# A change to a kernel

A Trainium2 kernel in Tile for eight cores. Each change is traced through the code before it is run; then its result is given, and at the end why.

## The inputs

From the reference program:

~~~python
kernel_name = 'mk_flamingo_gated_d1_seqx_r4_14b053'
~~~

The reference program's inputs, by name, type and shape, before any split over the cores:

~~~text
x: bfloat16 [32, 100, 256]
ctx_1024: bfloat16 [32, 361, 256]
g_xattn: bfloat16 [1]
g_ffn: bfloat16 [1]
L0_xattn_Wq: bfloat16 [256, 256]
L0_xattn_bq: bfloat16 [256]
L0_xattn_Wk: bfloat16 [256, 256]
L0_xattn_bk: bfloat16 [256]
L0_xattn_Wv: bfloat16 [256, 256]
L0_xattn_bv: bfloat16 [256]
L0_xattn_Wo: bfloat16 [256, 256]
L0_xattn_bo: bfloat16 [256]
L0_ffn_gate_weight: bfloat16 [8, 256]
L0_ffn_gate_bias: bfloat16 [8]
L0_ffn_up_weights: bfloat16 [8, 128, 256]
L0_ffn_down_weights: bfloat16 [8, 256, 128]
L0_ffn_shared_up_weight: bfloat16 [512, 256]
L0_ffn_shared_down_weight: bfloat16 [256, 512]
~~~

## The kernel

This version passes the check below.

~~~python
import numpy as np
import ml_dtypes
import concourse.tile as tile
from concourse import bass, mybir
BF = mybir.dt.bfloat16
F32 = mybir.dt.float32
ACT = mybir.ActivationFunctionType
ALU = mybir.AluOpType
AX = mybir.AxisListType
EIGHT = ("core_a", "core_b", "hbm")
GROUPS = [list(range(8))]
NB, SQ, SK, D, H = 4, 100, 361, 256, 16
KT = ((0, 121), (121, 120), (241, 120))
TT = ((0, 96), (96, 96), (192, 96), (288, 112))
def input_shard_spec():
    return {
        "x": (EIGHT, None, None),
        "ctx_1024": (EIGHT, None, None),
        "L0_ffn_up_weights": (EIGHT, None, None),
        "L0_ffn_down_weights": (EIGHT, None, None),
        "L0_ffn_shared_up_weight": (("core_a", "core_b"), "hbm"),
        "L0_ffn_shared_down_weight": ("hbm", ("core_a", "core_b")),
    }
def kernel(tc, ins, outs):
    nc = tc.nc
    out = outs[0].rearrange("b s d -> (b s) d").rearrange("(r t) d -> r t d", r=8)
    x = ins["x"].rearrange("b s d -> (b s) d")
    ctx = ins["ctx_1024"].rearrange("b s d -> (b s) d")
    ident_np = np.eye(128, dtype=np.float32).astype(ml_dtypes.bfloat16)
    p32 = np.arange(128) % 32
    mask_np = np.stack([(p32 < 16) * 0.25, (p32 >= 16) * 0.25], 1).astype(np.float32)
    ident_d = nc.inline_tensor(ident_np, name="ident_c")
    mask_d = nc.inline_tensor(mask_np, name="mask_c")
    with (
        tc.sbuf_pool(name="const", bufs=1) as cp,
        tc.sbuf_pool(name="work", bufs=2) as wp,
        tc.sbuf_pool(name="pp", bufs=4) as ppool,
        tc.psum_pool(name="scp", bufs=3) as scp,
        tc.psum_pool(name="avp", bufs=1) as avp,
        tc.psum_pool(name="gpp", bufs=4) as gpp,
    ):
        def gp(shape, dt=F32):
            return gpp.tile(shape, dt, name="gp", tag="gp")
        nc.scalar.preload_act_table_set("natural_log_exp_and_others")
        xall = cp.tile([128, 4, D], BF, name="xall")
        cg = [cp.tile([128, 3, D], BF, name=f"ctx{g}") for g in range(4)]
        wk, wq, wv, wo = (cp.tile([128, 2, D], BF, name=n) for n in ("wk", "wq", "wv", "wo"))
        ident = cp.tile([128, 128], BF, name="ident")
        mask = cp.tile([128, 2], F32, name="mask")
        bqk = cp.tile([128, 4], BF, name="bqk")
        gts = cp.tile([128, 2], BF, name="gts")
        gbias = cp.tile([128, 8], BF, name="gbias")
        wup = cp.tile([128, D], BF, name="wup")
        wdn = cp.tile([128, 2, 128], BF, name="wdn")
        wsu = cp.tile([128, 128], BF, name="wsu")
        wsd = cp.tile([128, 128], BF, name="wsd")
        gw = cp.tile([8, D], BF, name="gw")
        bvp = cp.tile([128, 2], BF, name="bvp")
        bor = cp.tile([1, D], BF, name="bor")
        def ctx_load(eng, g):
            if g < 3:
                eng.dma_start(out=cg[g][:], in_=ctx[g * 384:(g + 1) * 384, :].rearrange("(t p) d -> p t d", p=128))
            else:
                eng.dma_start(out=cg[3][:, 0:2, :], in_=ctx[1152:1408, :].rearrange("(t p) d -> p t d", p=128))
                eng.dma_start(out=cg[3][0:36, 2, :], in_=ctx[1408:1444, :])
        def w_load(eng, t, name):
            eng.dma_start(out=t[:], in_=ins[name].rearrange("(k p) d -> p k d", p=128))
        nc.sync.dma_start(out=xall[:96, 0:3, :], in_=x[0:288, :].rearrange("(t p) d -> p t d", p=96))
        nc.scalar.dma_start(out=ident[:], in_=ident_d[:, :])
        nc.sync.dma_start(out=xall[:112, 3, :], in_=x[288:400, :])
        ctx_load(nc.sync, 0)
        nc.scalar.dma_start(out=mask[:], in_=mask_d[:, :])
        w_load(nc.sync, wk, "L0_xattn_Wk")
        nc.scalar.dma_start(out=bqk[:, 0:2], in_=ins["L0_xattn_bq"].rearrange("(k p) -> p k", p=128))
        nc.scalar.dma_start(out=bqk[:, 2:4], in_=ins["L0_xattn_bk"].rearrange("(k p) -> p k", p=128))
        w_load(nc.sync, wq, "L0_xattn_Wq")
        w_load(nc.sync, wv, "L0_xattn_Wv")
        ctx_load(nc.sync, 1)
        nc.sync.dma_start(out=wup[:], in_=ins["L0_ffn_up_weights"].rearrange("e i h -> (e i) h"))
        nc.sync.dma_start(out=wdn[:], in_=ins["L0_ffn_down_weights"].rearrange("e (k p) i -> p (e k) i", p=128))
        nc.sync.dma_start(out=wsu[:], in_=ins["L0_ffn_shared_up_weight"][:, :])
        nc.sync.dma_start(out=wsd[:], in_=ins["L0_ffn_shared_down_weight"][:, :])
        ctx_load(nc.sync, 2)
        ctx_load(nc.sync, 3)
        for u in range(2):
            for c in range(2):
                r0 = c * 128 + u * 64
                nc.sync.dma_start(out=wo[c * 64:c * 64 + 64, u, :], in_=ins["L0_xattn_Wo"][r0:r0 + 64, :])
                nc.sync.dma_start(out=bvp[c * 64:c * 64 + 64, u:u + 1], in_=ins["L0_xattn_bv"][r0:r0 + 64][:, None])
        nc.sync.dma_start(out=bor[:], in_=ins["L0_xattn_bo"][None, :])
        nc.sync.dma_start(out=gts[:, 0:1], in_=ins["g_xattn"][None, :].to_broadcast([128, 1]))
        nc.sync.dma_start(out=gts[:, 1:2], in_=ins["g_ffn"][None, :].to_broadcast([128, 1]))
        nc.sync.dma_start(out=gbias[:], in_=ins["L0_ffn_gate_bias"][None, :].to_broadcast([128, 8]))
        nc.sync.dma_start(out=gw[:], in_=ins["L0_ffn_gate_weight"][:, :])
        ones = cp.tile([128, 2, 32], BF, name="ones")
        nc.vector.memset(ones[:], 0.0)
        nc.vector.memset(ones[:, 0, 0:16], 1.0)
        nc.vector.memset(ones[:, 1, 16:32], 1.0)
        onerow = cp.tile([1, 128], BF, name="onerow")
        nc.vector.memset(onerow[:], 1.0)
        vz = cp.tile([128, 12, 8, 64], BF, name="vz")
        vzu = vz[:].rearrange("p a h e -> p (a h e)").bitcast(mybir.dt.uint32)
        nc.vector.memset(vzu[:, 0:1536], 0)
        nc.gpsimd.memset(vzu[:, 1536:3072], 0)
        epst = cp.tile([128, 1], F32, name="epst")
        nc.vector.memset(epst[:], 1e-5)
        sent = cp.tile([128, 4, 32], F32, name="sent")
        nc.gpsimd.memset(sent[:], 3.0e38)
        sfp = cp.tile([128, 4, 2, 8], F32, name="sfp")
        nc.gpsimd.memset(sfp[:], -3.0e38)
        tg = cp.tile([128, 2], F32, name="tg")
        nc.scalar.activation(tg[:], gts[:], ACT.Exp, scale=2.0)
        nc.vector.tensor_scalar(out=tg[:], in0=tg[:], scalar1=1.0, scalar2=None, op0=ALU.add)
        nc.vector.reciprocal(tg[:], tg[:])
        nc.vector.tensor_scalar(out=tg[:], in0=tg[:], scalar1=-2.0, scalar2=1.0, op0=ALU.mult, op1=ALU.add)
        bm = cp.tile([128, 2, 2], F32, name="bm")
        for c in range(2):
            nc.vector.tensor_scalar(out=bm[:, c, :], in0=mask[:], scalar1=bqk[:, c:c + 1], scalar2=None, op0=ALU.mult)
        def layernorm(src, n, dst):
            st = wp.tile([128, 6], F32, name="st", bufs=4)
            mv = wp.tile([128, 2], F32, name="mv", bufs=4)
            rs = wp.tile([128, 1], F32, name="rs", bufs=4)
            nc.vector.bn_stats(out=st[:n], in_=src)
            nc.vector.bn_aggr(out=mv[:n], in_=st[:n])
            nc.scalar.activation(rs[:n], mv[:n, 1:2], ACT.Ln, bias=epst[:n])
            nc.scalar.activation(rs[:n], rs[:n], ACT.Exp, scale=-0.5)
            nc.vector.tensor_scalar(out=dst, in0=src, scalar1=mv[:n, 0:1], scalar2=rs[:n], op0=ALU.subtract, op1=ALU.mult)
        xnT = cp.tile([128, 2, 400], BF, name="xnT")
        for i, (t0, n) in enumerate(TT):
            xn = wp.tile([128, D], BF, name="xn")
            layernorm(xall[:n, i, :], n, xn[:n])
            ps = gp([128, 2, 128], BF)
            for k in range(2):
                nc.tensor.transpose(ps[:, k, 0:n], xn[:n, k * 128:(k + 1) * 128], ident[:n, :n])
            nc.vector.tensor_copy(xnT[:, :, t0:t0 + n], ps[:, :, 0:n])
        qb = cp.tile([128, 2, 2, 400], BF, name="qb")
        for c in range(2):
            ps = gp([128, 400])
            for k in range(2):
                nc.tensor.matmul(ps[:], wq[:, k, c * 128:(c + 1) * 128], xnT[:, k, :], start=k == 0, stop=k == 1)
            for ab in range(2):
                nc.scalar.activation(qb[:, c, ab, :], ps[:], ACT.Identity, bias=bm[:, c, ab:ab + 1], scale=mask[:, ab:ab + 1])
        ctxT = cp.tile([128, 2, 1444], BF, name="ctxT")
        def ctx_group(g):
            w = 384 if g < 3 else 292
            ps = gp([128, 2, 384], BF)
            for t in range(3):
                n = min(128, w - t * 128)
                for k in range(2):
                    nc.tensor.transpose(ps[:, k, t * 128:t * 128 + n], cg[g][:n, t, k * 128:(k + 1) * 128], ident[:n, :n])
            nc.vector.tensor_copy(ctxT[:, :, g * 384:g * 384 + w], ps[:, :, 0:w])
        kT = cp.tile([128, 2, 1444], BF, name="kT")
        def kproj(b):
            for c in range(2):
                ps = gp([128, SK])
                for k in range(2):
                    nc.tensor.matmul(ps[:], wk[:, k, c * 128:(c + 1) * 128], ctxT[:, k, b * SK:(b + 1) * SK], start=k == 0, stop=k == 1)
                nc.vector.tensor_scalar(out=kT[:, c, b * SK:(b + 1) * SK], in0=ps[:], scalar1=bqk[:, 2 + c:3 + c], scalar2=None, op0=ALU.add)
        def vproj(b):
            for js in ((0,), (1, 2)):
                ps = gp([128, len(js), D])
                for jj, j in enumerate(js):
                    k0, kn = KT[j]
                    for k in range(2):
                        nc.tensor.matmul(ps[:kn, jj, :], ctxT[:, k, b * SK + k0:b * SK + k0 + kn], wv[:, k, :], start=k == 0, stop=k == 1)
                kn = KT[js[0]][1]
                src = ps[:kn].rearrange("p j (h a d) -> p (j h) a d", h=8, a=2)
                dst = vz[:kn, b * 3 + js[0]:b * 3 + js[0] + len(js)].rearrange("p j h e -> p (j h) e")
                base = dst[:, :, 0:16]
                dst4 = bass.AP(tensor=base.tensor, offset=base.offset, ap=[base.ap[0], base.ap[1], [48, 2], base.ap[2]])
                nc.vector.tensor_copy(dst4, src)
        attnT = cp.tile([128, 2, 400], BF, name="attnT")
        def attention(b):
            av = avp.tile([128, 512], F32, name="av")
            for j, (k0, kn) in enumerate(KT):
                for r4 in range(4):
                    u, i = r4 // 2, r4 % 2
                    sc = scp.tile([128, 512], F32, name="sc")
                    r = 32 * r4
                    for c in range(2):
                        nc.tensor.matmul(
                            sc[:kn, c * 200:(c + 1) * 200],
                            kT[r:r + 32, c, b * SK + k0:b * SK + k0 + kn],
                            qb[r:r + 32, c, :, b * SQ:(b + 1) * SQ],
                            start=True, stop=True)
                    if i == 0:
                        p = ppool.tile([128, 2, 400], BF, name="p")
                    nc.scalar.activation(p[:kn, i], sc[:kn, 0:400], ACT.Exp)
                    if i == 0:
                        continue
                    for z in range(2):
                        for ab in range(2):
                            for c in range(2):
                                for i in range(2):
                                    q = 32 * (2 * c + i)
                                    o = av[q:q + 32, z * 256 + u * 100:z * 256 + u * 100 + 100]
                                    w = vz[:kn, b * 3 + j, c * 4 + 2 * u + i, ab * 32:ab * 32 + 32] if z == 0 else ones[:kn, ab, :]
                                    nc.tensor.matmul(o, w, p[:kn, i, c * 200 + ab * 100:c * 200 + ab * 100 + 100],
                                                     start=(j == 0 and u == 0 and z == 0 and ab == 0),
                                                     stop=(j == 2 and ab == 1), skip_group_check=True)
            lz = wp.tile([128, 200], F32, name="lz")
            rz = wp.tile([128, 200], F32, name="rz")
            nc.scalar.activation(lz[:], av[:, 256:456], ACT.Ln)
            nc.scalar.activation(rz[:], lz[:], ACT.Exp, scale=-1.0)
            nc.vector.tensor_tensor(out=attnT[:, :, b * SQ:(b + 1) * SQ], in0=av[:, 0:200].rearrange("p (u q) -> p u q", u=2),
                                    in1=rz[:].rearrange("p (u q) -> p u q", u=2), op=ALU.mult)
        fmine = cp.tile([128, 768], BF, name="fmine")
        fall = cp.tile([128, 8, 768], BF, name="fall")
        gT = cp.tile([128, 2, 8], BF, name="gT")
        bias = cp.tile([128, D], F32, name="bias")
        xb = cp.tile([128, 4, D], F32, name="xb")
        def ffn_weights():
            ps = gp([128, 768], BF)
            for k in range(2):
                nc.tensor.transpose(ps[:, k * 128:(k + 1) * 128], wup[:, k * 128:(k + 1) * 128], ident[:])
                nc.tensor.transpose(ps[:, 384 + k * 128:384 + (k + 1) * 128], wdn[:, k, :], ident[:])
            nc.tensor.transpose(ps[:, 256:384], wsu[:], ident[:])
            nc.tensor.transpose(ps[:, 640:768], wsd[:], ident[:])
            nc.vector.tensor_copy(fmine[:], ps[:])
            with tc.collective(replica_groups=GROUPS, shared_outs=[fall[:]], sems=1) as cc:
                inc = cc.remote_dma_broadcast_einops(fall[:], fmine[:], remote_sem=cc.sems[0], repeat="R p f -> S p R f")
                cc.wait_inc(cc.sems[0], 16, acquire=[fall[:]])
            ps = gp([128, 2, 8], BF)
            for k in range(2):
                nc.tensor.transpose(ps[:, k, :], gw[:, k * 128:(k + 1) * 128], ident[:8, :8])
            nc.vector.tensor_copy(gT[:], ps[:])
            bvb = cp.tile([128, 2, 128], BF, name="bvb")
            nc.vector.tensor_copy(bvb[:], bvp[:].unsqueeze(2).to_broadcast([128, 2, 128]))
            ps = gp([128, D])
            for u in range(2):
                nc.tensor.matmul(ps[:], bvb[:, u, :], wo[:, u, :], start=u == 0, stop=False)
            nc.tensor.matmul(ps[:], onerow[:], bor[:], start=False, stop=True)
            nc.vector.tensor_scalar(out=bias[:], in0=ps[:], scalar1=tg[:, 0:1], scalar2=None, op0=ALU.mult)
            for i, (t0, n) in enumerate(TT):
                nc.gpsimd.tensor_tensor(out=xb[:n, i, :], in0=xall[:n, i, :], in1=bias[:n], op=ALU.add)
        mine = cp.tile([128, 4, D], BF, name="mine")
        def ffn(i):
            t0, n = TT[i]
            ps = gp([128, D])
            for u in range(2):
                nc.tensor.matmul(ps[:n], attnT[:, u, t0:t0 + n], wo[:, u, :], start=u == 0, stop=u == 1)
            x1 = wp.tile([128, D], F32, name="x1")
            nc.vector.scalar_tensor_tensor(out=x1[:n], in0=ps[:n], scalar=tg[:n, 0:1], in1=xb[:n, i, :], op0=ALU.mult, op1=ALU.add)
            xn = wp.tile([128, D], BF, name="xn2")
            layernorm(x1[:n], n, xn[:n])
            ps = gp([128, 2, 128], BF)
            for k in range(2):
                nc.tensor.transpose(ps[:, k, 0:n], xn[:n, k * 128:(k + 1) * 128], ident[:n, :n])
            xT = wp.tile([128, 2, 128], BF, name="xT")
            nc.vector.tensor_copy(xT[:, :, 0:n], ps[:, :, 0:n])
            lg = gp([128, 8])
            for k in range(2):
                nc.tensor.matmul(lg[:n], xT[:, k, 0:n], gT[:, k, :], start=k == 0, stop=k == 1)
            sc = wp.tile([128, 8], F32, name="rsc")
            nc.scalar.activation(sc[:n], lg[:n], ACT.Exp, scale=-1.0)
            nc.vector.tensor_scalar(out=sc[:n], in0=sc[:n], scalar1=1.0, scalar2=None, op0=ALU.add)
            nc.vector.reciprocal(sc[:n], sc[:n])
            sf = sfp[:, i]
            nc.vector.tensor_tensor(out=sf[:n, :, 0:4], in0=sc[:n].rearrange("p (g e) -> p g e", g=2), in1=gbias[:n].rearrange("p (g e) -> p g e", g=2), op=ALU.add)
            t8 = wp.tile([128, 2, 8], F32, name="t8")
            for g in range(2):
                nc.vector.max(out=t8[:n, g, :], in_=sf[:n, g, :])
            gs = wp.tile([128, 2], F32, name="gs")
            nc.vector.tensor_tensor(out=gs[:n], in0=t8[:n, :, 0], in1=t8[:n, :, 1], op=ALU.add)
            mk = wp.tile([128, 8], F32, name="mk")
            for g in range(2):
                nc.vector.scalar_tensor_tensor(out=mk[:n, g * 4:g * 4 + 4], in0=gs[:n, 0:1].to_broadcast([n, 4]), scalar=gs[:n, 1:2],
                                               in1=sf[:n, g, 0:4], op0=ALU.is_ge if g == 0 else ALU.is_lt, op1=ALU.mult)
            m8 = sent[:, i]
            nc.vector.max(out=m8[:n, 0:8], in_=mk[:n])
            rp = wp.tile([128, 8], F32, name="rp")
            nc.vector.match_replace(out=rp[:n], in_to_replace=m8[:n].rearrange("p (a b) -> p a b", b=8)[:, :, 0:2], in_values=mk[:n], imm_value=-3.0e38)
            w8 = wp.tile([128, 8], F32, name="w8")
            ws = wp.tile([128, 1], F32, name="ws")
            nc.vector.scalar_tensor_tensor(out=w8[:n], in0=rp[:n], scalar=-3.0e38, in1=sc[:n], op0=ALU.is_equal, op1=ALU.mult, accum_out=ws[:n])
            nc.vector.tensor_scalar(out=ws[:n], in0=ws[:n], scalar1=1e-20, scalar2=0.4, op0=ALU.add, op1=ALU.mult)
            nc.vector.reciprocal(ws[:n], ws[:n])
            cw = wp.tile([128, 8], BF, name="cw")
            nc.vector.tensor_scalar(out=cw[:n], in0=w8[:n], scalar1=ws[:n], scalar2=None, op0=ALU.mult)
            r2s = []
            for g in range(3):
                ps = gp([128, 4, 128])
                for e in range(4):
                    for k in range(2):
                        lw = fall[:, g * 4 + e, k * 128:(k + 1) * 128] if g < 2 else fall[:, 2 * e + k, 256:384]
                        nc.tensor.matmul(ps[:, e, 0:n], lw, xT[:, k, 0:n], start=k == 0, stop=k == 1)
                r = wp.tile([128, 4, 128], BF, name="r", bufs=3)
                nc.scalar.activation(r[:, :, 0:n], ps[:, :, 0:n], ACT.Relu)
                r2 = wp.tile([128, 4, 128], BF, name="r2", bufs=4)
                if g < 2:
                    pc = gp([128, 4, 128])
                    for e in range(4):
                        nc.tensor.matmul(pc[:, e, 0:n], cw[:n, g * 4 + e:g * 4 + e + 1].to_broadcast([n, 128]), ident[:n, :n], start=True, stop=True)
                    rw = wp.tile([128, 4, 128], BF, name="rw", bufs=3)
                    nc.vector.tensor_tensor(out=rw[:, :, 0:n], in0=r[:, :, 0:n], in1=pc[:, :, 0:n], op=ALU.mult)
                    nc.vector.tensor_tensor(out=r2[:, :, 0:n], in0=r[:, :, 0:n], in1=rw[:, :, 0:n], op=ALU.mult)
                else:
                    nc.vector.tensor_tensor(out=r2[:, :, 0:n], in0=r[:, :, 0:n], in1=r[:, :, 0:n], op=ALU.mult)
                r2s.append(r2)
            ps = gp([128, D])
            for g in range(3):
                for e in range(4):
                    rw_ = fall[:, g * 4 + e, 384:640] if g < 2 else fall[:, 2 * e:2 * e + 2, 640:768]
                    nc.tensor.matmul(ps[:n], r2s[g][:, e, 0:n], rw_, start=(g == 0 and e == 0), stop=(g == 2 and e == 3))
            nc.vector.scalar_tensor_tensor(out=mine[:n, i, :], in0=ps[:n], scalar=tg[:n, 1:2], in1=x1[:n], op0=ALU.mult, op1=ALU.add)
        ctx_group(0)
        kproj(0)
        vproj(0)
        for b in range(4):
            attention(b)
            if b < 3:
                ctx_group(b + 1)
                kproj(b + 1)
                vproj(b + 1)
            if b == 0:
                ffn_weights()
        for i in range(4):
            ffn(i)
        every = [cp.tile([128, 8, D], BF, name=f"every{i}") for i in range(4)]
        with tc.collective(replica_groups=GROUPS, shared_outs=[e[:] for e in every], sems=4) as cc:
            for i, (t0, n) in enumerate(TT):
                cc.remote_dma_broadcast_einops(every[i][:n], mine[:n, i, :], remote_sem=cc.sems[i], repeat="R p f -> S p R f")
            for i, (t0, n) in enumerate(TT):
                cc.wait_inc(cc.sems[i], 16, acquire=[every[i][:n]])
        for i, (t0, n) in enumerate(TT):
            nc.sync.dma_start(out=out[:, t0:t0 + n, :].rearrange("r p d -> p r d"), in_=every[i][:n])
~~~

## The check

Each version is built for the chip and then run in the instruction-level simulator with its race detector on. The run must end, and the outputs must be finite and agree with the reference within bounds. A version can fail by a data race, a semaphore race, a deadlock, NaN or inf, wrong values, a read of memory that it has not written, or a refusal by the build. The simulator fills memory that was never written with NaN and refuses most reads of bytes that still belong to an earlier tile. Tile gives a tile its slot at its first write; tiles of one tag take their slots in the order in which the code first writes them, while other ready work may be reordered; a deadlock over slots is found when the kernel is built.

## Change 1, to the kernel above

~~~diff
--- before.py
+++ after.py
@@ -35,9 +35,9 @@
         tc.sbuf_pool(name="const", bufs=1) as cp,
         tc.sbuf_pool(name="work", bufs=2) as wp,
         tc.sbuf_pool(name="pp", bufs=4) as ppool,
-        tc.psum_pool(name="scp", bufs=3) as scp,
+        tc.psum_pool(name="scp", bufs=4) as scp,
         tc.psum_pool(name="avp", bufs=1) as avp,
-        tc.psum_pool(name="gpp", bufs=4) as gpp,
+        tc.psum_pool(name="gpp", bufs=3) as gpp,
     ):
         def gp(shape, dt=F32):
             return gpp.tile(shape, dt, name="gp", tag="gp")
@@ -65,15 +65,16 @@
                 eng.dma_start(out=cg[3][0:36, 2, :], in_=ctx[1408:1444, :])
         def w_load(eng, t, name):
             eng.dma_start(out=t[:], in_=ins[name].rearrange("(k p) d -> p k d", p=128))
-        nc.sync.dma_start(out=xall[:96, 0:3, :], in_=x[0:288, :].rearrange("(t p) d -> p t d", p=96))
+        nc.sync.dma_start(out=xall[:96, 0:2, :], in_=x[0:192, :].rearrange("(t p) d -> p t d", p=96))
         nc.scalar.dma_start(out=ident[:], in_=ident_d[:, :])
-        nc.sync.dma_start(out=xall[:112, 3, :], in_=x[288:400, :])
         ctx_load(nc.sync, 0)
+        w_load(nc.scalar, wk, "L0_xattn_Wk")
+        w_load(nc.sync, wq, "L0_xattn_Wq")
         nc.scalar.dma_start(out=mask[:], in_=mask_d[:, :])
-        w_load(nc.sync, wk, "L0_xattn_Wk")
         nc.scalar.dma_start(out=bqk[:, 0:2], in_=ins["L0_xattn_bq"].rearrange("(k p) -> p k", p=128))
         nc.scalar.dma_start(out=bqk[:, 2:4], in_=ins["L0_xattn_bk"].rearrange("(k p) -> p k", p=128))
-        w_load(nc.sync, wq, "L0_xattn_Wq")
+        nc.sync.dma_start(out=xall[:96, 2, :], in_=x[192:288, :])
+        nc.sync.dma_start(out=xall[:112, 3, :], in_=x[288:400, :])
         w_load(nc.sync, wv, "L0_xattn_Wv")
         ctx_load(nc.sync, 1)
         nc.sync.dma_start(out=wup[:], in_=ins["L0_ffn_up_weights"].rearrange("e i h -> (e i) h"))
@@ -100,8 +101,8 @@
         nc.vector.memset(onerow[:], 1.0)
         vz = cp.tile([128, 12, 8, 64], BF, name="vz")
         vzu = vz[:].rearrange("p a h e -> p (a h e)").bitcast(mybir.dt.uint32)
-        nc.vector.memset(vzu[:, 0:1536], 0)
-        nc.gpsimd.memset(vzu[:, 1536:3072], 0)
+        for j in range(4):
+            nc.gpsimd.memset(vzu[:, j * 768:(j + 1) * 768], 0)
         epst = cp.tile([128, 1], F32, name="epst")
         nc.vector.memset(epst[:], 1e-5)
         sent = cp.tile([128, 4, 32], F32, name="sent")
@@ -126,20 +127,21 @@
             nc.scalar.activation(rs[:n], rs[:n], ACT.Exp, scale=-0.5)
             nc.vector.tensor_scalar(out=dst, in0=src, scalar1=mv[:n, 0:1], scalar2=rs[:n], op0=ALU.subtract, op1=ALU.mult)
         xnT = cp.tile([128, 2, 400], BF, name="xnT")
-        for i, (t0, n) in enumerate(TT):
-            xn = wp.tile([128, D], BF, name="xn")
-            layernorm(xall[:n, i, :], n, xn[:n])
+        xns = [cp.tile([128, D], BF, name=f"xn{i}") for i in range(4)]
+        qb = cp.tile([128, 2, 2, 400], BF, name="qb")
+        def ln1_t(i):
+            t0, n = TT[i]
             ps = gp([128, 2, 128], BF)
             for k in range(2):
-                nc.tensor.transpose(ps[:, k, 0:n], xn[:n, k * 128:(k + 1) * 128], ident[:n, :n])
+                nc.tensor.transpose(ps[:, k, 0:n], xns[i][:n, k * 128:(k + 1) * 128], ident[:n, :n])
             nc.vector.tensor_copy(xnT[:, :, t0:t0 + n], ps[:, :, 0:n])
-        qb = cp.tile([128, 2, 2, 400], BF, name="qb")
-        for c in range(2):
-            ps = gp([128, 400])
-            for k in range(2):
-                nc.tensor.matmul(ps[:], wq[:, k, c * 128:(c + 1) * 128], xnT[:, k, :], start=k == 0, stop=k == 1)
-            for ab in range(2):
-                nc.scalar.activation(qb[:, c, ab, :], ps[:], ACT.Identity, bias=bm[:, c, ab:ab + 1], scale=mask[:, ab:ab + 1])
+        def qproj(lo, hi):
+            for c in range(2):
+                ps = gp([128, hi - lo])
+                for k in range(2):
+                    nc.tensor.matmul(ps[:], wq[:, k, c * 128:(c + 1) * 128], xnT[:, k, lo:hi], start=k == 0, stop=k == 1)
+                nc.scalar.activation(qb[:, c, 0, lo:hi], ps[:], ACT.Identity, bias=bm[:, c, 0:1], scale=mask[:, 0:1])
+                nc.vector.tensor_scalar(out=qb[:, c, 1, lo:hi], in0=ps[:], scalar1=mask[:, 1:2], scalar2=bm[:, c, 1:2], op0=ALU.mult, op1=ALU.add)
         ctxT = cp.tile([128, 2, 1444], BF, name="ctxT")
         def ctx_group(g):
             w = 384 if g < 3 else 292
@@ -150,14 +152,14 @@
                     nc.tensor.transpose(ps[:, k, t * 128:t * 128 + n], cg[g][:n, t, k * 128:(k + 1) * 128], ident[:n, :n])
             nc.vector.tensor_copy(ctxT[:, :, g * 384:g * 384 + w], ps[:, :, 0:w])
         kT = cp.tile([128, 2, 1444], BF, name="kT")
-        def kproj(b):
-            for c in range(2):
+        def kproj(b, c):
+            if True:
                 ps = gp([128, SK])
                 for k in range(2):
                     nc.tensor.matmul(ps[:], wk[:, k, c * 128:(c + 1) * 128], ctxT[:, k, b * SK:(b + 1) * SK], start=k == 0, stop=k == 1)
                 nc.vector.tensor_scalar(out=kT[:, c, b * SK:(b + 1) * SK], in0=ps[:], scalar1=bqk[:, 2 + c:3 + c], scalar2=None, op0=ALU.add)
-        def vproj(b):
-            for js in ((0,), (1, 2)):
+        def vproj(b, js):
+            if True:
                 ps = gp([128, len(js), D])
                 for jj, j in enumerate(js):
                     k0, kn = KT[j]
@@ -170,40 +172,48 @@
                 dst4 = bass.AP(tensor=base.tensor, offset=base.offset, ap=[base.ap[0], base.ap[1], [48, 2], base.ap[2]])
                 nc.vector.tensor_copy(dst4, src)
         attnT = cp.tile([128, 2, 400], BF, name="attnT")
-        def attention(b):
-            av = avp.tile([128, 512], F32, name="av")
-            for j, (k0, kn) in enumerate(KT):
-                for r4 in range(4):
-                    u, i = r4 // 2, r4 % 2
-                    sc = scp.tile([128, 512], F32, name="sc")
-                    r = 32 * r4
+        UNITS = [(b, j, u) for b in range(4) for j in range(3) for u in range(2)]
+        live = {}
+        def scores(n):
+            b, j, u = UNITS[n]
+            k0, kn = KT[j]
+            scs = [scp.tile([128, 512], F32, name="sc") for _ in range(2)]
+            p = ppool.tile([128, 2, 400], BF, name="p")
+            for c in range(2):
+                for i in range(2):
+                    r = 32 * (2 * u + i)
+                    nc.tensor.matmul(
+                        scs[i][:kn, c * 200:(c + 1) * 200],
+                        kT[r:r + 32, c, b * SK + k0:b * SK + k0 + kn],
+                        qb[r:r + 32, c, :, b * SQ:(b + 1) * SQ],
+                        start=True, stop=True)
+            for i in range(2):
+                nc.scalar.activation(p[:kn, i], scs[i][:kn, 0:400], ACT.Exp)
+            live[n] = p
+        def avstep(n):
+            b, j, u = UNITS[n]
+            kn = KT[j][1]
+            p = live.pop(n)
+            if j == 0 and u == 0:
+                live["av"] = avp.tile([128, 512], F32, name="av")
+            av = live["av"]
+            for z in range(2):
+                for ab in range(2):
                     for c in range(2):
-                        nc.tensor.matmul(
-                            sc[:kn, c * 200:(c + 1) * 200],
-                            kT[r:r + 32, c, b * SK + k0:b * SK + k0 + kn],
-                            qb[r:r + 32, c, :, b * SQ:(b + 1) * SQ],
-                            start=True, stop=True)
-                    if i == 0:
-                        p = ppool.tile([128, 2, 400], BF, name="p")
-                    nc.scalar.activation(p[:kn, i], sc[:kn, 0:400], ACT.Exp)
-                    if i == 0:
-                        continue
-                    for z in range(2):
-                        for ab in range(2):
-                            for c in range(2):
-                                for i in range(2):
-                                    q = 32 * (2 * c + i)
-                                    o = av[q:q + 32, z * 256 + u * 100:z * 256 + u * 100 + 100]
-                                    w = vz[:kn, b * 3 + j, c * 4 + 2 * u + i, ab * 32:ab * 32 + 32] if z == 0 else ones[:kn, ab, :]
-                                    nc.tensor.matmul(o, w, p[:kn, i, c * 200 + ab * 100:c * 200 + ab * 100 + 100],
-                                                     start=(j == 0 and u == 0 and z == 0 and ab == 0),
-                                                     stop=(j == 2 and ab == 1), skip_group_check=True)
-            lz = wp.tile([128, 200], F32, name="lz")
-            rz = wp.tile([128, 200], F32, name="rz")
-            nc.scalar.activation(lz[:], av[:, 256:456], ACT.Ln)
-            nc.scalar.activation(rz[:], lz[:], ACT.Exp, scale=-1.0)
-            nc.vector.tensor_tensor(out=attnT[:, :, b * SQ:(b + 1) * SQ], in0=av[:, 0:200].rearrange("p (u q) -> p u q", u=2),
-                                    in1=rz[:].rearrange("p (u q) -> p u q", u=2), op=ALU.mult)
+                        for i in range(2):
+                            q = 32 * (2 * c + i)
+                            o = av[q:q + 32, z * 256 + u * 100:z * 256 + u * 100 + 100]
+                            w = vz[:kn, b * 3 + j, c * 4 + 2 * u + i, ab * 32:ab * 32 + 32] if z == 0 else ones[:kn, ab, :]
+                            nc.tensor.matmul(o, w, p[:kn, i, c * 200 + ab * 100:c * 200 + ab * 100 + 100],
+                                             start=(j == 0 and u == 0 and z == 0 and ab == 0),
+                                             stop=(j == 2 and ab == 1), skip_group_check=True)
+            if j == 2 and u == 1:
+                lz = wp.tile([128, 200], F32, name="lz")
+                rz = wp.tile([128, 200], F32, name="rz")
+                nc.scalar.activation(lz[:], av[:, 256:456], ACT.Ln)
+                nc.scalar.activation(rz[:], lz[:], ACT.Exp, scale=-1.0)
+                nc.vector.tensor_tensor(out=attnT[:, :, b * SQ:(b + 1) * SQ], in0=av[:, 0:200].rearrange("p (u q) -> p u q", u=2),
+                                        in1=rz[:].rearrange("p (u q) -> p u q", u=2), op=ALU.mult)
         fmine = cp.tile([128, 768], BF, name="fmine")
         fall = cp.tile([128, 8, 768], BF, name="fall")
         gT = cp.tile([128, 2, 8], BF, name="gT")
@@ -220,6 +230,7 @@
             with tc.collective(replica_groups=GROUPS, shared_outs=[fall[:]], sems=1) as cc:
                 inc = cc.remote_dma_broadcast_einops(fall[:], fmine[:], remote_sem=cc.sems[0], repeat="R p f -> S p R f")
                 cc.wait_inc(cc.sems[0], 16, acquire=[fall[:]])
+        def ffn_consts():
             ps = gp([128, 2, 8], BF)
             for k in range(2):
                 nc.tensor.transpose(ps[:, k, :], gw[:, k * 128:(k + 1) * 128], ident[:8, :8])
@@ -239,15 +250,17 @@
             ps = gp([128, D])
             for u in range(2):
                 nc.tensor.matmul(ps[:n], attnT[:, u, t0:t0 + n], wo[:, u, :], start=u == 0, stop=u == 1)
-            x1 = wp.tile([128, D], F32, name="x1")
+            x1 = wp.tile([128, D], F32, name="x1", bufs=4)
             nc.vector.scalar_tensor_tensor(out=x1[:n], in0=ps[:n], scalar=tg[:n, 0:1], in1=xb[:n, i, :], op0=ALU.mult, op1=ALU.add)
             xn = wp.tile([128, D], BF, name="xn2")
             layernorm(x1[:n], n, xn[:n])
+            yield
             ps = gp([128, 2, 128], BF)
             for k in range(2):
                 nc.tensor.transpose(ps[:, k, 0:n], xn[:n, k * 128:(k + 1) * 128], ident[:n, :n])
             xT = wp.tile([128, 2, 128], BF, name="xT")
             nc.vector.tensor_copy(xT[:, :, 0:n], ps[:, :, 0:n])
+            yield
             lg = gp([128, 8])
             for k in range(2):
                 nc.tensor.matmul(lg[:n], xT[:, k, 0:n], gT[:, k, :], start=k == 0, stop=k == 1)
@@ -277,45 +290,81 @@
             nc.vector.reciprocal(ws[:n], ws[:n])
             cw = wp.tile([128, 8], BF, name="cw")
             nc.vector.tensor_scalar(out=cw[:n], in0=w8[:n], scalar1=ws[:n], scalar2=None, op0=ALU.mult)
-            r2s = []
+            rs = []
             for g in range(3):
                 ps = gp([128, 4, 128])
                 for e in range(4):
                     for k in range(2):
                         lw = fall[:, g * 4 + e, k * 128:(k + 1) * 128] if g < 2 else fall[:, 2 * e + k, 256:384]
                         nc.tensor.matmul(ps[:, e, 0:n], lw, xT[:, k, 0:n], start=k == 0, stop=k == 1)
-                r = wp.tile([128, 4, 128], BF, name="r", bufs=3)
+                r = wp.tile([128, 4, 128], BF, name="r", bufs=6)
                 nc.scalar.activation(r[:, :, 0:n], ps[:, :, 0:n], ACT.Relu)
-                r2 = wp.tile([128, 4, 128], BF, name="r2", bufs=4)
-                if g < 2:
-                    pc = gp([128, 4, 128])
-                    for e in range(4):
-                        nc.tensor.matmul(pc[:, e, 0:n], cw[:n, g * 4 + e:g * 4 + e + 1].to_broadcast([n, 128]), ident[:n, :n], start=True, stop=True)
-                    rw = wp.tile([128, 4, 128], BF, name="rw", bufs=3)
-                    nc.vector.tensor_tensor(out=rw[:, :, 0:n], in0=r[:, :, 0:n], in1=pc[:, :, 0:n], op=ALU.mult)
-                    nc.vector.tensor_tensor(out=r2[:, :, 0:n], in0=r[:, :, 0:n], in1=rw[:, :, 0:n], op=ALU.mult)
-                else:
-                    nc.vector.tensor_tensor(out=r2[:, :, 0:n], in0=r[:, :, 0:n], in1=r[:, :, 0:n], op=ALU.mult)
-                r2s.append(r2)
+                rs.append(r)
+                if g == 2:
+                    r2s = wp.tile([128, 4, 128], BF, name="r2s", bufs=2)
+                    nc.gpsimd.tensor_tensor(out=r2s[:, :, 0:n], in0=r[:, :, 0:n], in1=r[:, :, 0:n], op=ALU.mult)
+                yield
+            r2 = []
+            for g in range(2):
+                pc = gp([128, 4, 128])
+                for e in range(4):
+                    nc.tensor.matmul(pc[:, e, 0:n], cw[:n, g * 4 + e:g * 4 + e + 1].to_broadcast([n, 128]), ident[:n, :n], start=True, stop=True)
+                rw = wp.tile([128, 4, 128], BF, name="rw", bufs=3)
+                nc.vector.tensor_tensor(out=rw[:, :, 0:n], in0=rs[g][:, :, 0:n], in1=pc[:, :, 0:n], op=ALU.mult)
+                t = wp.tile([128, 4, 128], BF, name="r2", bufs=4)
+                nc.vector.tensor_tensor(out=t[:, :, 0:n], in0=rs[g][:, :, 0:n], in1=rw[:, :, 0:n], op=ALU.mult)
+                r2.append(t)
+            r2.append(r2s)
+            yield
             ps = gp([128, D])
-            for g in range(3):
+            for gi, g in enumerate((2, 0, 1)):
                 for e in range(4):
                     rw_ = fall[:, g * 4 + e, 384:640] if g < 2 else fall[:, 2 * e:2 * e + 2, 640:768]
-                    nc.tensor.matmul(ps[:n], r2s[g][:, e, 0:n], rw_, start=(g == 0 and e == 0), stop=(g == 2 and e == 3))
+                    nc.tensor.matmul(ps[:n], r2[g][:, e, 0:n], rw_, start=(gi == 0 and e == 0), stop=(gi == 2 and e == 3))
             nc.vector.scalar_tensor_tensor(out=mine[:n, i, :], in0=ps[:n], scalar=tg[:n, 1:2], in1=x1[:n], op0=ALU.mult, op1=ALU.add)
-        ctx_group(0)
-        kproj(0)
-        vproj(0)
+            yield
+        gens = [ffn(i) for i in range(4)]
+        F = lambda i: lambda: next(gens[i])
+        fill = {n: [] for n in range(32)}
+        for b in range(3):
+            for dn, f in ((0, lambda b=b: ctx_group(b + 1)), (1, lambda b=b: kproj(b + 1, 0)), (2, lambda b=b: kproj(b + 1, 1)),
+                          (3, lambda b=b: vproj(b + 1, (0,))), (4, lambda b=b: vproj(b + 1, (1, 2)))):
+                fill[6 * b + dn].append(f)
+        fill[0] += [lambda: ln1_t(2), lambda: ln1_t(3), lambda: qproj(192, 400)]
+        fill[1].append(ffn_weights)
+        fill[2].append(ffn_consts)
         for b in range(4):
-            attention(b)
-            if b < 3:
-                ctx_group(b + 1)
-                kproj(b + 1)
-                vproj(b + 1)
-            if b == 0:
-                ffn_weights()
-        for i in range(4):
-            ffn(i)
+            for dn in (7, 9, 10, 11, 12, 14, 16):
+                fill.setdefault(6 * b + dn, []).append(F(b))
+        pe = tc.manual_schedule(engines={mybir.EngineType.PE})
+        with pe:
+            for i in range(4):
+                t0, n = TT[i]
+                layernorm(xall[:n, i, :], n, xns[i][:n])
+            warm = cp.tile([128, 512], BF, name="warm")
+            nc.vector.memset(warm[:], 0.0)
+            wps = gp([128, 512])
+            for _ in range(9):
+                nc.tensor.matmul(wps[:], warm[:, 0:128], warm[:], start=True, stop=True)
+            ln1_t(0)
+            ln1_t(1)
+            ctx_group(0)
+            qproj(0, 192)
+            kproj(0, 0)
+            kproj(0, 1)
+            scores(0)
+            vproj(0, (0,))
+            vproj(0, (1, 2))
+            for n in range(24):
+                if n < 23:
+                    scores(n + 1)
+                for f in fill[n]:
+                    f()
+                avstep(n)
+            for n in sorted(fill):
+                if n >= 24:
+                    for f in fill[n]:
+                        f()
         every = [cp.tile([128, 8, D], BF, name=f"every{i}") for i in range(4)]
         with tc.collective(replica_groups=GROUPS, shared_outs=[e[:] for e in every], sems=4) as cc:
             for i, (t0, n) in enumerate(TT):
~~~

### Trace

1. The hunks in order.
- PSUM pools: `scp` 3 to 4, `gpp` 4 to 3, `avp` stays 1.
- Loads: `xall` is split as 0:2, 2 and 3; `wk` moves to the scalar queue; `wq` is issued earlier.
- `vz` is cleared by four gpsimd memsets.
- First layernorm: `xns` constants, `ln1_t(i)`, and `qproj(lo, hi)` with its second half on Vector.
- `kproj(b, c)` and `vproj(b, js)` are cut into pieces.
- `attention` becomes `scores(n)` and `avstep(n)` over 24 `UNITS`.
- `ffn_weights` is split, giving `ffn_consts`.
- `ffn` becomes a generator; `r` gets 6 slots, `x1` 4, and there is a new tag `r2s` on gpsimd.
- The main order comes from the `fill` table under `tc.manual_schedule` for PE, with a `warm` burst.

2. PSUM space. 4 + 1 + 3 = 8 banks. The largest `gp` shapes are `[128, 2, 256]`, `[128, 4, 128]` and `[128, 512]` in F32, each 2048 bytes. `[128, 2, 384]` in BF is 1536 bytes, and `qproj` takes at most 208 × 4 = 832 bytes. All tiles fit in one bank and the eight banks are exactly used.

3. Loads. `x[0:192]` fills slots 0 and 1 at 96 rows, `x[192:288]` fills slot 2, and `x[288:400]` fills slot 3 on 112 rows. These match `TT`. `wk` and `wq` are whole-tile loads, and nothing reads any of them before the load that Tile tracks.

4. Memset of `vz`. 12·8·64 = 6144 BF elements are 3072 uint32 words; 4 × 768 = 3072. Piece j covers three of the twelve indices, which is batch j. Does the Vector write in `vproj` come after the Pool clear? Both write the same bytes of one tile, so Tile puts a semaphore between the engines. In the earlier code the second half was already cleared by Pool and then written by Vector through the same `dst4`. Columns 16:48 stay zero, as the `ab*32` slices need.

5. `qproj`. Is the Vector form equal to the Identity activation? `ps * mask[:,1:2] + bm[:,c,1:2]` is scale then bias with two F32 pointer scalars, which share a dtype as the Trainium skill's page on DVE scalar operands requires. There is one PSUM input and the output is SBUF. `qproj(0,192)` follows `ln1_t(0)` and `ln1_t(1)`, which write `xnT` columns 0:96 and 96:192. The call in `fill[0]` follows `ln1_t(2)` and `ln1_t(3)`, columns 192:400. Equal values, and every column is written first.

6. Who writes what `scores` reads? `scores(0)` to `scores(5)` use batch 0: `qb` columns 0:100, written by `qproj(0,192)`, and `kT` 0:361, from group 0 columns 0:384. `scores(6)` is traced at n=5 and uses `qb` 100:200, which needs `qproj(192,400)` from n=0, and `kT` of batch 1 from n=1 and n=2. Batch 1 takes `ctxT` 361:722, covered by groups 0 and 1. `scores(18)` at n=17 needs group 3, traced at n=12, and `kproj(3, …)` at n=13 and 14. `vproj(1)` at n=3 and 4 precedes `avstep(6)`. Order holds for the first, middle and last batch.

7. Score banks. Could two row tiles write one bank? In a unit, `scs[0]` takes only row 64u and `scs[1]` only 64u+32. With four slots, unit u=0 uses slots 0 and 1, u=1 uses 2 and 3, and reuse waits on the Exp that reads the slot. First writes are c=0,i=0 and then c=0,i=1, the order of allocation. The two c halves are single start-and-stop products into disjoint columns 0:200 and 200:400, so clearing bits of the bank loses no sum. No collision follows from the new interleave.

8. `av` accumulation. The Trainium skill's PSUM page says a first matmul clears bits over the bank on the quadrants written. Starts occur at j=0,u=0,z=0,ab=0 for the four q values 0, 32, 64, 96, one per quadrant, before any other matmul there. The later u and z regions find clear bits and overwrite, then accumulate. The loop order equals the old one. The single `av` slot is first written for batch 1 at `avstep(6)`, after the Ln and multiply of batch 0 that depend only on `avstep(5)` and earlier. `live["av"]` is replaced only at j=0,u=0. The accumulation is intact.

9. Probability tiles. `scores(n+1)` precedes `avstep(n)`, so two `p` tiles are live against four slots. `live.pop(n)` always finds its key.

10. Generator count. `ffn` yields after layernorm, after `xT`, three times in the g loop, after `r2`, and at the end: 7. The list `(7, 9, 10, 11, 12, 14, 16)` has 7 entries, so no StopIteration occurs. For b=3 the keys are 25, 27, 28, 29, 30, 32, 34; `setdefault` makes 32 and 34, and the sorted tail loop runs all six keys from 27 up plus 25. All four `mine` parts get written.

11. Data for `ffn`. Row tile i needs attention of batches up to i: tile 1 is 96:192 (batches 0 and 1), tile 2 is 192:288 (batches 1 and 2), tile 3 is 288:400 (batches 2 and 3). Batch i ends at `avstep(6i+5)` and the tile starts at n=6i+7. `ffn_consts` at n=2 writes `xb`, `gT` and `bias`; `fall` is acquired in `ffn_weights` at n=1 and read at n=10. Nothing is read early.

12. Slot cycles under a fixed PE order. Does any `gp` tile wait on a later PE instruction for its release? `wps` has no reader and frees after its matmuls. Transposes, `lg`, `ps` and `pc` are read by Vector or Scalar work that needs only earlier PE results: `pc` needs `rs[g]` and `cw`, both from earlier steps. With three slots this delays PE but forms no cycle. At n=16 the final step of `ffn(0)` was appended before the third step of `ffn(1)`, so `r`, `r2`, `r2s`, `cw` and `xT` never need more than their slots; `x1` has one slot per tile.

13. `r2s` and the last sum. Pool reads and writes SBUF only, BF operands, legal for it. `r2` holds `[t0, t1, r2s]`, so g=2 picks the shared part with `fall[:, 2e:2e+2, 640:768]`. The order 2, 0, 1 has start at gi=0,e=0 and stop at gi=2,e=3: same sum.

14. Collective inside the manual block. The waits remain `wait_inc(cc.sems[0], 16, …)`, and its input `fmine` depends on transposes already traced on PE. All cores run one order. How `manual_schedule` treats a collective is not printed.

15. Forecast. No fault is found. The riskiest new access is PE's fixed order with three `gp` slots, closed by each tile's readers needing only earlier PE work, as in `avstep(n)` following `scores(n + 1)` and the fills. A pass is expected, with a small remainder for a scheduling deadlock.

Verdict before the run: it passes the check (chance of passing: 86 in 100).

### Result

The version passed the check.

## Why change 1 passed

A near version read memory that it had not written, or went out of bounds:

~~~text
concourse.bass_interp.WorkerFailure: Worker process crashed during simulation: 1 (exit code 1), 2 (exit code 1), 3 (exit code 1), 4 (exit code 1), 5 (exit code 1), 7 (exit code 1), 8 (exit code 1)
Worker 1 raised RuntimeError: Attempt to read data for sbuf tensor xnT_191 (id: 35) accessed memory that's partially uninitialized
(The other workers' errors are in this exception's `raised`, and on stderr.)
~~~

From that version to this one:

~~~diff
--- before.py
+++ after.py
@@ -331,5 +331,5 @@
                           (3, lambda b=b: vproj(b + 1, (0,))), (4, lambda b=b: vproj(b + 1, (1, 2)))):
                 fill[6 * b + dn].append(f)
-        fill[0] += [lambda: ln1_t(2), lambda: ln1_t(3), lambda: qproj(200, 400)]
+        fill[0] += [lambda: ln1_t(2), lambda: ln1_t(3), lambda: qproj(192, 400)]
         fill[1].append(ffn_weights)
         fill[2].append(ffn_consts)
@@ -350,5 +350,5 @@
             ln1_t(1)
             ctx_group(0)
-            qproj(0, 200)
+            qproj(0, 192)
             kproj(0, 0)
             kproj(0, 1)
~~~

The easiest place to break is the split of the query projection. `ln1_t(i)` writes `xnT[:, :, t0:t0 + n]`, and `TT` starts its third tile at 192. After `ln1_t(0)` and `ln1_t(1)` only columns 0:192 of `xnT` are written.

`qproj(0, 192)` reads exactly `xnT[:, k, 0:192]`. `qproj(192, 400)` runs in `fill[0]` behind `ln1_t(2)` and `ln1_t(3)`, which write 192:288 and 288:400. Batch 0 needs only `qb` columns 0:100. Batch 1 needs 100:200, first read by `scores(6)`, called at n=5, so the late half arrives in time.

The near version cut at 200, a batch boundary, not a tile boundary. Its `qproj(0, 200)` read eight columns, 192:200, whose writer `ln1_t(2)` came later in the code. The message names `xnT` as "partially uninitialized", which fits 192 written columns of 200. It does not print the columns or the instruction, but these two lines are the whole difference between the versions.

The deciding rule is the check's own: a version can fail by a read of memory that it has not written, as the near version's read of `xnT` did. The code supplies the numbers. Tile orders a read behind writes already traced, so it could not hold the matmul for a later `ln1_t(2)`. The near version on a chip: not run.

The trace in hindsight. Step 5 decided it: it matched `qproj(0,192)` with columns 0:96 and 96:192, and the late call with `ln1_t(2)` and `ln1_t(3)`. Step 6 added that `scores(6)` comes at n=5, after the second half.



Step 15 ranked the fixed PE order with three `gp` slots as the riskiest place; the near run shows the `xnT` boundary broke in practice, and step 5 had closed that. The pass settles for the build the slot-cycle doubt of steps 12 and 15. Step 14 rested on the unprinted treatment of a collective inside `manual_schedule`; the run accepts it here.

To carry over. When a whole-tensor projection is split so that part of it runs early, check that the early part reads only columns that code before it has written, here up to 192 from `TT`; the boundary its consumer uses, here the 200 of the batches, can lie past them.
